# A change to a kernel

A Trainium2 kernel in raw Bass. Each change is traced through the code before it is run; then its result is given, and at the end why.

## The kernel

This version passes the check below. Lines that stand in the diff are not repeated here, as marked.

~~~python
from contextlib import ExitStack
import concourse.bass as bass
# ... lines 3 to 8 stand in the diff
AX = mybir.AxisListType
P = 128
B = 1024
T = B // P
S = 16
D = 16
Q = S * D
F = 39
K = 16
H = D
R = 8
GF = P // (2 * R)
G = -(-F // GF)
W = GF * R
HP = H // 2
# ... lines 24 to 64 stand in the diff
        def psum(name, shape, dt=F32):
            return ctx.enter_context(nc.psum_tensor(name, shape, dt))
# ... lines 67 to 76 stand in the diff
        alpha_r = sb("alpha_r", [P, 2, G, K])
        w_sb = sb("w_sb", [P, 2, H])
        hv_sb = sb("hv_sb", [P, 2])
        wbd = sb("wbd", [P, 2, H, K])
        a1_sb = sb("a1_sb", [W, 2, 2, P])
        a1t_sb = sb("a1t_sb", [P, 2, 2, P])
        coef = sb("coef", [P, G, HP, 2, K])
        w1_sb = sb("w1_sb", [P, 2, N1])
        w1d_sb = sb("w1d_sb", [DC, N1])
        w2_sb = sb("w2_sb", [P, M1, N2])
        w3_sb = sb("w3_sb", [P, M2])
# ... lines 88 to 97 stand in the diff
        z_sb = sb("z_sb", [P, 2, 2, P])
        h1_sb = sb("h1_sb", [P, M1, P])
        h2_sb = sb("h2_sb", [P, M2, P])
        y_sb = sb("y_sb", [P, T])
        xp = [psum(f"xp{i}", [P, HP, P]) for i in range(2)]
        ep = psum("ep", [P, 4, P])
# ... lines 104 to 121 stand in the diff
        a1_done = sem("a1_done")
        a1_copied = sem("a1_copied")
        a1t_done = sem("a1t_done")
# ... lines 125 to 134 stand in the diff
        z_done = sem("z_done")
        z_ready = sem("z_ready")
        h1_done = sem("h1_done")
        h1_ready = sem("h1_ready")
        h2_done = sem("h2_done")
        h2_ready = sem("h2_ready")
# ... lines 141 to 154 stand in the diff
            sp.dma_start(x0_sb[:, 2:T, :], x0_v[:, 2:T, :]).then_inc(s_x0[1], 16)
            sp.dma_start(w1_sb[:], w_top1_z.rearrange("(q p) n -> p q n", p=P)).then_inc(s_w1, 16)
            sp.dma_start(w1d_sb[:], w_top1_d).then_inc(s_w1, 16)
            sp.dma_start(dense_sb[:], dense_t).then_inc(s_w1, 16)
            sp.dma_start(b1_sb[:], b_top1).then_inc(s_w1, 16)
            sp.dma_start(w2_sb[:], w_top2.rearrange("(m p) n -> p m n", p=P)).then_inc(s_w2, 16)
            sp.dma_start(w3_sb[:], w_top3).then_inc(s_w2, 16)
            sp.dma_start(b2_sb[:], b_top2).then_inc(s_w2, 16)
            sp.wait_ge(y_ready, T)
            sp.dma_start(out.rearrange("(p t) o -> p (t o)", t=T), y_sb[:]).then_inc(s_out, 16)
# ... lines 165 to 241 stand in the diff
                                            coef[:, g, pair, :, :].rearrange("p h k -> p (h k)"),
# ... lines 243 to 265 stand in the diff
                                                start=(k == 0), stop=(k == M1 - 1))
                last.then_inc(h2_done, 1)
            def layer3(t):
                pe.wait_ge(h2_ready, t + 1)
                for k in range(M2):
# ... lines 271 to 303 stand in the diff
            steps = [0]
            def step(ins):
# ... lines 306 to 317 stand in the diff
                last = nc.vector.scalar_tensor_tensor(
                    out=wbd[:, dh, :, :], in0=w_sb[:, dh, :].unsqueeze(2).broadcast_to([P, H, K]),
# ... lines 320 to 337 stand in the diff
                s = (slot + g) % 2
# ... lines 339 to 351 stand in the diff
        def _(act):
# ... lines 353 to 360 stand in the diff
                for dh in range(2):
# ... lines 362 to 369 stand in the diff
                last.then_inc(coef_ready, 1)
            def repeat_x0(t, slot, gs):
                for g in gs:
                    if g == 0 and isinstance(t, int) and t < 3:
                        act.wait_ge(s_x0[min(t, 2) // 2], 16)
                    if g == 0 and not (isinstance(t, int) and t < 2):
                        act.wait_ge(xt_done, (t - 1) * G)
                    n = min(GF, F - g * GF)
                    src = x0_sb[:, bass.ds(t, 1), g * GF * H:(g * GF + n) * H]
# ... lines 379 to 405 stand in the diff
            def relu1(t):
                act.wait_ge(h1_done, t + 1)
                for m in range(M1):
                    last = nc.scalar.activation(h1_sb[:, m, :], hp1[:, m, :], ACT.Relu, bias=b1_sb[:, m:m + 1])
                last.then_inc(h1_ready, 1)
            def relu2(t):
                act.wait_ge(h2_done, t + 1)
                for m in range(M2):
                    last = nc.scalar.activation(h2_sb[:, m, :], h2_ps[:, m, :], ACT.Relu, bias=b2_sb[:, m:m + 1])
                last.then_inc(h2_ready, 1)
            def copy_y(t):
# ... lines 417 to 446 stand in the diff
            copy_y(T - 1)
def kernel(**inputs):
    import numpy as np
    import ml_dtypes
    import concourse.bacc as bacc
    from concourse.bass_utils import run_bass_kernel_spmd as run
    nc = bacc.Bacc("TRN2", target_bir_lowering=False, num_devices=1)
    arrays = {}
    def give(name, a):
        a = np.ascontiguousarray(a)
        arrays["in_" + name] = a
        return nc.dram_tensor("in_" + name, a.shape, mybir.dt.from_np(a.dtype), kind="ExternalInput").ap()
    dense = np.asarray(inputs["dense_ctx"])
    w_top1 = np.asarray(inputs["W_top1"])
    ids = give("ids", inputs["ids"])
    tables = [give(f"tbl_{f}", inputs[f"tbl_{f}"]) for f in range(S)]
    x0 = give("r_x0", inputs["r_x0"])
    w_top1_z = give("w_top1_z", w_top1[0:K * H].reshape(K, H, N1).transpose(1, 0, 2).reshape(K * H, N1))
    w_top1_d = give("w_top1_d", w_top1[K * H:])
    b_top1 = give("b_top1", np.asarray(inputs["b_top1"]).reshape(M1, P).T)
    w_top2 = give("w_top2", inputs["W_top2"])
    b_top2 = give("b_top2", np.asarray(inputs["b_top2"]).reshape(M2, P).T)
    w_top3 = give("w_top3", np.asarray(inputs["W_top3"]).reshape(M2, P).T)
    dense_t = give("dense_t", dense.reshape(P, T, DC).transpose(2, 1, 0).reshape(DC, B))
    w_dk = give("w_dk", np.asarray(inputs["L0_rec_w"]).transpose(2, 0, 1).reshape(D * K, H))
    hv_dk = give("hv_dk", np.asarray(inputs["L0_rec_hv"])[:, :, 0].T.reshape(2, P).T)
# ... lines 473 to 479 stand in the diff
    i = np.arange(GF)[None, None, None, :, None]
# ... lines 481 to 494 stand in the diff
~~~

## The check

Each version is built for the chip and then run in the instruction-level simulator with its race detector on. The run must end, and the outputs must be finite and agree with the reference within bounds. A version can fail by a data race, a semaphore race, a deadlock, NaN or inf, wrong values, a read of memory that it has not written, or a refusal by the build. The simulator fills memory that was never written with NaN and refuses most reads of bytes that still belong to an earlier tile.

## Change 1, to the kernel above

~~~diff
--- before.py
+++ after.py
@@ -3,6 +3,7 @@
 from concourse import mybir
 F32 = mybir.dt.float32
 BF16 = mybir.dt.bfloat16
+F16 = mybir.dt.float16
 I32 = mybir.dt.int32
 ALU = mybir.AluOpType
 ACT = mybir.ActivationFunctionType
@@ -24,41 +25,37 @@
 N1, N2 = 512, 256
 M1, M2 = N1 // P, N2 // P
 DC = 16
-EPAD = 272
-def windows():
+EPAD = Q + 2 * R
+GA = 3
+FIELDS_A = 10
+LP = 125
+LMAX = 10
+T2 = T // 2
+HB = T2 * P
+def window_grid():
     width = S * K
-    starts = []
-    for i in range(F):
-        first, last = width * i // F, (width * i + width - 1) // F
-        starts.append((max(0, last - R + 1), min(first, Q - R)))
-    return starts
-def window_runs():
-    bounds = windows()
-    runs, i = [], 0
-    while i < F:
-        best = (1, 1, bounds[i][0], 0)
-        for q0 in range(bounds[i][0], bounds[i][1] + 1):
-            for step in (6, 7):
-                n = 0
-                while i + n < F:
-                    q = q0 + 13 * (n // 2) + step * (n % 2)
-                    if not bounds[i + n][0] <= q <= bounds[i + n][1]:
-                        break
-                    n += 1
-                n -= n % 2
-                if n > best[0]:
-                    best = (n, n // 2, q0, step)
-        runs.append((i, best[1], best[2], best[3], best[0]))
-        i += best[0]
-    return runs
-def window_starts():
-    starts = []
-    for field, pairs, q0, step, n in window_runs():
-        starts += [q0 + 13 * (m // 2) + step * (m % 2) for m in range(n)]
-    return starts
+    grid = []
+    for g in range(G):
+        fields = range(g * GF, min((g + 1) * GF, F))
+        bounds = [(max(0, (width * i + width - 1) // F - R + 1), width * i // F) for i in fields]
+        fits = [(q0, step) for q0 in range(bounds[0][0], bounds[0][1] + 1) for step in (6, 7)
+                if all(lo <= q0 + 13 * (n // 2) + step * (n % 2) <= hi for n, (lo, hi) in enumerate(bounds))]
+        grid.append(fits[0])
+    return grid
+GRID = window_grid()
+assert GRID[GA][0] >= FIELDS_A * D - R and GRID[GA - 1][0] + 13 * 3 + 7 + R <= FIELDS_A * D
+def small_tables(rows):
+    return [(f, n // LP) for f, n in enumerate(rows) if n % LP == 0 and n <= LP * LMAX]
 def tower(nc, ids, tables, x0, w_top1_z, w_top1_d, b_top1, w_top2, b_top2, w_top3, dense_t,
-          w_dk, hv_dk, alpha, meets, consts, out):
-    runs = window_runs()
+          w_dk, hv_dk, alpha, meets, consts, small, out):
+    NS = len(small)
+    AT = [sum(j for f, j in small[:n]) for n in range(NS + 1)]
+    SLOTS = AT[NS]
+    large = [f for f in range(S) if f not in [f for f, j in small]]
+    large_a = [f for f in large if f < FIELDS_A]
+    large_b = [f for f in large if f >= FIELDS_A]
+    late = [[n for n in (2 * t, 2 * t + 1) if n < NS] for t in range(3)]
+    assert sum(len(n) for n in late) == NS
     with ExitStack() as ctx:
         def sb(name, shape, dt=F32):
             return ctx.enter_context(nc.sbuf_tensor(name, shape, dt))
@@ -67,10 +64,12 @@
         def sem(name):
             return ctx.enter_context(nc.semaphore(name))
         ids_sb = sb("ids_sb", [P, T, S], I32)
-        cst = sb("cst", [P, P + K + 2])
+        ids_f = sb("ids_f", [P, T, S])
+        cst = sb("cst", [P, P + K + 2 + SLOTS])
         ident = cst[:, 0:P]
         same_k = cst[:, P:P + K]
         of_h = cst[:, P + K:P + K + 2]
+        slot_row = cst[:, P + K + 2:]
         meets_sb = sb("meets_sb", [P, G, D, W], BF16)
         alpha_sb = sb("alpha_sb", [P, G, K])
         alpha3 = sb("alpha3", [P, G, 3, K], BF16)
@@ -88,10 +87,14 @@
         b1_sb = sb("b1_sb", [P, M1])
         b2_sb = sb("b2_sb", [P, M2])
         dense_sb = sb("dense_sb", [DC, B])
+        tab_sb = sb("tab_sb", [LP, SLOTS, D])
+        tab3 = sb("tab3", [LP, SLOTS, 3, D], BF16)
+        tab_r = sb("tab_r", [LP, SLOTS, D])
+        ids_bc = sb("ids_bc", [LP, NS, B], F16)
+        onehot = sb("onehot", [LP, SLOTS, HB], BF16)
         x0_sb = sb("x0_sb", [P, T, F * H])
         x_rep = sb("x_rep", [P, 2, G, H, GF, R])
-        e_sb = sb("e_sb", [P, 2, EPAD])
-        e_win = sb("e_win", [P, 2, G * W])
+        e_sb = sb("e_sb", [P, T, EPAD])
         e_both = sb("e_both", [P, 2, G, 2, W])
         et_sb = sb("et_sb", [P, 2, G, P])
         x_sb = sb("x_sb", [P, 2, HP, P])
@@ -104,18 +107,28 @@
         hp1 = psum("hp1", [P, M1, P])
         zp = psum("zp", [P, 4, P])
         mp = psum("mp", [P, 4, P])
-        e4_ps, y_ps, h2_ps = mp[:, 0, :], mp[:, 1, 0:1], mp[:, 2:4, :]
+        y_ps, h2_ps = ep[:, GA, 0:1], mp[:, 2:4, :]
         s_ids = sem("s_ids")
-        s_pad = sem("s_pad")
-        rep_pad = sem("rep_pad")
         s_cst = sem("s_cst")
         s_meets = sem("s_meets")
         s_alpha = sem("s_alpha")
         s_w = sem("s_w")
+        s_tab = sem("s_tab")
         s_w1 = sem("s_w1")
         s_w2 = sem("s_w2")
         s_x0 = [sem("s_x0_0"), sem("s_x0_1")]
-        s_e = [sem("s_e_0"), sem("s_e_1")]
+        s_ea = [sem("s_ea_0"), sem("s_ea_1")]
+        s_eb = [sem("s_eb_0"), sem("s_eb_1")]
+        e_pad = sem("e_pad")
+        rep_pad = sem("rep_pad")
+        ids_cast = sem("ids_cast")
+        bc_done = sem("bc_done")
+        bc_copied = sem("bc_copied")
+        tab_step = sem("tab_step")
+        tab_ready = sem("tab_ready")
+        oh_ready = sem("oh_ready")
+        oh_done = sem("oh_done")
+        oh_taken = sem("oh_taken")
         split_step = sem("split_step")
         alpha_split = sem("alpha_split")
         wbd_ready = sem("wbd_ready")
@@ -125,10 +138,12 @@
         a1t_copied = sem("a1t_copied")
         coef_done = sem("coef_done")
         coef_ready = sem("coef_ready")
-        act_step = sem("act_step")
-        win_ready = sem("win_ready")
-        et_done = sem("et_done")
-        et_ready = sem("et_ready")
+        wina_ready = sem("wina_ready")
+        winb_ready = sem("winb_ready")
+        eta_done = sem("eta_done")
+        etb_done = sem("etb_done")
+        eta_ready = sem("eta_ready")
+        etb_ready = sem("etb_ready")
         rep_ready = sem("rep_ready")
         xt_done = sem("xt_done")
         x_ready = sem("x_ready")
@@ -141,14 +156,24 @@
         y_done = sem("y_done")
         y_ready = sem("y_ready")
         s_out = sem("s_out")
-        def a1_bank(g, dh):
-            bank = xp[g % 2][0:W, 4 * dh:4 * dh + 4, :].rearrange("p c b -> p (c b)")
-            return bank[:, 0:8 * 3 * K].rearrange("p (d s k) -> p d s k", s=3, k=K)
+        def flat(bank):
+            return bank.rearrange("p a b -> p (a b)")
+        def a1_bank(dh):
+            return flat([zp, mp][dh][0:W])[:, 0:8 * 3 * K].rearrange("p (d s k) -> p d s k", s=3, k=K)
+        def bc_bank(half):
+            return xp[0][:, 4 * half:4 * half + 4, :]
+        def oh_bank(half, n):
+            bank = xp[1][:, 4 * (n % 2):4 * (n % 2) + 4, :] if half == 0 else hp1[:]
+            at = 0 if half == 0 else T2 * 3 * D * (n % 2)
+            return flat(bank)[:, at:at + T2 * 3 * D].rearrange("p (t s d) -> p t s d", s=3, d=D)
         block = ctx.enter_context(nc.Block())
         @block.sync
         def _(sp):
             sp.dma_start(ids_sb[:], ids.rearrange("(p t) f -> p t f", t=T)).then_inc(s_ids, 16)
             sp.dma_start(alpha_sb[:], alpha.rearrange("(g n) k -> n g k", n=P)).then_inc(s_alpha, 16)
+            for n, (f, j) in enumerate(small):
+                sp.dma_start(tab_sb[:, AT[n]:AT[n + 1], :],
+                             tables[f].rearrange("(p j) d -> p j d", j=j)).then_inc(s_tab, 16)
             sp.dma_start(meets_sb[:], meets).then_inc(s_meets, 16)
             x0_v = x0.rearrange("(p t) i h -> p t (i h)", t=T)
             sp.dma_start(x0_sb[:, 0:2, :], x0_v[:, 0:2, :]).then_inc(s_x0[0], 16)
@@ -165,77 +190,105 @@
             sp.wait_ge(s_out, 16)
         @block.gpsimd
         def _(pool):
-            nc.gpsimd.memset(e_win[:, :, F * R:], 0.0).then_inc(s_pad, 1)
+            nc.gpsimd.memset(e_sb[:, :, Q:], 0.0).then_inc(e_pad, 1)
             nc.gpsimd.memset(x_rep[:, :, G - 1, :, F - (G - 1) * GF:, :], 0.0).then_inc(rep_pad, 1)
             pool.wait_ge(s_ids, 16)
             for t in range(T):
-                if t >= 2:
-                    pool.wait_ge(win_ready, t - 1)
-                for f in range(S):
-                    pool.indirect_dma_start(e_sb[:, t % 2, f * D:(f + 1) * D], None, tables[f],
-                                            bass.IndirectOffsetOnAxis(ids_sb[:, t, f:f + 1], 0)).then_inc(s_e[t % 2], 16)
+                for s_e, fields in ((s_ea, large_a), (s_eb, large_b)):
+                    if t >= 2:
+                        pool.wait_ge(s_e[t % 2], 16 * len(fields) * (t // 2))
+                    for f in fields:
+                        pool.indirect_dma_start(e_sb[:, t, f * D:(f + 1) * D], None, tables[f],
+                                                bass.IndirectOffsetOnAxis(ids_sb[:, t, f:f + 1], 0))\
+                            .then_inc(s_e[t % 2], 16)
         @block.tensor
         def _(pe):
+            def spread_ids(n):
+                f = small[n][0]
+                for half in range(2):
+                    if n >= 1:
+                        pe.wait_ge(bc_copied, 2 * (n - 1) + half + 1)
+                    for c in range(T2):
+                        last = nc.tensor.transpose(bc_bank(half)[:, c, :],
+                                                   ids_f[:, T2 * half + c, f:f + 1].broadcast_to([P, P]), ident)
+                    last.then_inc(bc_done, 1)
+            def look_up(half, n):
+                pe.wait_ge(oh_ready, half * NS + n + 1)
+                if half == 0 and n >= 2:
+                    pe.wait_ge(oh_taken, n - 1)
+                for c in range(T2):
+                    for j in range(AT[n], AT[n + 1]):
+                        last = nc.tensor.matmul(oh_bank(half, n)[:, c, :, :], onehot[:, j, c * P:(c + 1) * P],
+                                                tab3[:, j, :, :], start=(j == AT[n]), stop=(j == AT[n + 1] - 1))
+                last.then_inc(oh_done, 1)
             def a1(g):
-                if g >= 2:
-                    pe.wait_ge(a1_copied, g - 1)
+                if g >= 1:
+                    pe.wait_ge(a1_copied, g)
                 for d in range(D):
-                    last = nc.tensor.matmul(a1_bank(g, d // 8)[:, d % 8, :, :], meets_sb[:, g, d, :],
+                    last = nc.tensor.matmul(a1_bank(d // 8)[:, d % 8, :, :], meets_sb[:, g, d, :],
                                             alpha3[:, g, :, :], start=True, stop=True)
                 last.then_inc(a1_done, 1)
-            def a1t_and_coef(g):
+            def a1_turn(g):
                 pe.wait_ge(a1_copied, g + 1)
                 if g >= 1:
                     pe.wait_ge(a1t_copied, g)
                 for dh in range(2):
                     last = nc.tensor.transpose(ep[:, dh, 0:W], a1_sb[:, g % 2, dh, :], ident[0:W, 0:W])
                 last.then_inc(a1t_done, 1)
+            def coefficients(g):
                 pe.wait_ge(a1t_copied, g + 1)
                 if g >= 1:
                     pe.wait_ge(coef_ready, g)
                 for dh in range(2):
-                    last = nc.tensor.matmul(hp1[:, 0:2, :].rearrange("p a b -> p (a b)"),
-                                            a1t_sb[:, g % 2, dh, :], wbd[:, dh, :, :],
+                    last = nc.tensor.matmul(flat(hp1[:, 0:2, :]), a1t_sb[:, g % 2, dh, :], wbd[:, dh, :, :],
                                             start=(dh == 0), stop=(dh == 1))
                 last.then_inc(coef_done, 1)
+            pe.wait_ge(s_cst, 16)
+            pe.wait_ge(ids_cast, 1)
+            spread_ids(0)
+            spread_ids(1)
             pe.wait_ge(s_meets, 16)
             pe.wait_ge(alpha_split, 1)
-            a1(0)
-            pe.wait_ge(s_cst, 16)
+            pe.wait_ge(tab_ready, 1)
             pe.wait_ge(wbd_ready, 1)
-            for g in range(G):
-                if g + 1 < G:
-                    a1(g + 1)
-                a1t_and_coef(g)
-            pe.wait_ge(a1_copied, G)
-            pe.wait_ge(coef_ready, G)
-            pe.wait_ge(s_w1, 64)
-            pe.wait_ge(s_w2, 48)
+            for n in range(max(NS, G + 1)):
+                if n < G:
+                    a1(n)
+                if n < NS:
+                    look_up(0, n)
+                if n < G:
+                    a1_turn(n)
+                if n + 2 < NS:
+                    spread_ids(n + 2)
+                if n < G:
+                    coefficients(n)
+            pe.wait_ge(bc_copied, 2 * NS)
+            pe.wait_ge(oh_taken, NS)
             def x0_turn(t, slot, g):
                 pe.wait_ge(rep_ready, t * G + g + 1)
                 if not (isinstance(t, int) and t == 0 and g < 2):
                     pe.wait_ge(x_ready, t * G + (g - 1))
-                if isinstance(t, int) and t == 0 and g < 2:
-                    pe.wait_ge(a1_copied, G)
                 for pair in range(HP):
                     last = nc.tensor.transpose(
                         xp[(slot + g) % 2][:, pair, :],
                         x_rep[:, slot, g, 2 * pair:2 * pair + 2, :, :].rearrange("p h i r -> p (h i r)"), ident)
                 last.then_inc(xt_done, 1)
-            def window_turn(t, slot):
-                pe.wait_ge(win_ready, t + 1)
-                if not (isinstance(t, int) and t == 0):
-                    pe.wait_ge(et_ready, 2 * t)
-                if not (isinstance(t, int) and t == 0):
-                    pe.wait_ge(z_ready, t)
-                for g in range(G):
-                    dst = ep[:, g, :] if g < 4 else e4_ps
-                    last = nc.tensor.transpose(dst, e_both[:, slot, g, :, :].rearrange("p h w -> p (h w)"), ident)
-                last.then_inc(et_done, 1)
+            def windows_a(t, slot):
+                pe.wait_ge(wina_ready, t + 1)
+                if not (isinstance(t, int) and t < 2):
+                    pe.wait_ge(y_ready, t - 1)
+                for g in range(GA):
+                    last = nc.tensor.transpose(ep[:, g, :], e_both[:, slot, g, :, :].rearrange("p h w -> p (h w)"),
+                                               ident)
+                last.then_inc(eta_done, 1)
+            def windows_b(t, slot):
+                pe.wait_ge(winb_ready, t + 1)
+                for g in range(GA, G):
+                    last = nc.tensor.transpose(mp[:, g - GA, :],
+                                               e_both[:, slot, g, :, :].rearrange("p h w -> p (h w)"), ident)
+                last.then_inc(etb_done, 1)
             def z_sum(t, slot, g):
                 pe.wait_ge(x_ready, t * G + g + 1)
-                if g == 0 and not (isinstance(t, int) and t == 0):
-                    pe.wait_ge(z_ready, t)
                 for pair in range(HP):
                     zh, c = pair // 4, pair % 4
                     last = nc.tensor.matmul(zp[32 * c:32 * c + 32, zh, :],
@@ -243,23 +296,19 @@
                                             x_sb[:, (slot + g) % 2, pair, :],
                                             start=(g == 0 and zh == 0), stop=(g == G - 1), skip_group_check=True)
                 last.then_inc(z_done, 1)
-            def layer1(t, slot, ms):
-                if 0 in ms:
-                    pe.wait_ge(z_ready, t + 1)
-                for m in ms:
+            def layer1(t, slot):
+                pe.wait_ge(z_ready, t + 1)
+                for m in range(M1):
                     cols = slice(m * P, (m + 1) * P)
                     nc.tensor.matmul(hp1[:, m, :], w1_sb[:, 0, cols], z_sb[:, slot, 0, :], start=True, stop=False)
                     nc.tensor.matmul(hp1[:, m, :], w1_sb[:, 1, cols], z_sb[:, slot, 1, :], start=False, stop=False)
                     last = nc.tensor.matmul(hp1[:, m, :], w1d_sb[:, cols], dense_sb[:, bass.ds(t * P, P)],
                                             start=False, stop=True)
-                if M1 - 1 in ms:
-                    last.then_inc(h1_done, 1)
-            def layer2(t):
+                last.then_inc(h1_done, 1)
+            def layer2(t, windows=True):
                 pe.wait_ge(h1_ready, t + 1)
-                if isinstance(t, int) and t == T - 1:
-                    pe.wait_ge(y_ready, t)
-                else:
-                    pe.wait_ge(et_ready, 2 * (t + 2))
+                if windows:
+                    pe.wait_ge(etb_ready, t + 2)
                 for m in range(M2):
                     for k in range(M1):
                         last = nc.tensor.matmul(h2_ps[:, m, :], w2_sb[:, k, m * P:(m + 1) * P], h1_sb[:, k, :],
@@ -271,33 +320,49 @@
                     last = nc.tensor.matmul(y_ps, h2_sb[:, k, :], w3_sb[:, k:k + 1],
                                             start=(k == 0), stop=(k == M2 - 1))
                 last.then_inc(y_done, 1)
-            def chunk(t, slot, first=False):
-                x0_turn(t, slot, 0)
-                x0_turn(t, slot, 1)
-                window_turn(t, slot)
+            def chunk(t, slot, first=False, last=False, looked_up=0):
+                windows_a(t, slot)
                 if not first:
-                    layer1(t - 1, 1 - slot, [0, 1])
+                    if looked_up:
+                        pe.wait_ge(oh_taken, looked_up)
+                    layer1(t - 1, 1 - slot)
+                windows_b(t, slot)
                 z_sum(t, slot, 0)
                 x0_turn(t, slot, 2)
-                if not first:
-                    layer1(t - 1, 1 - slot, [2, 3])
                 z_sum(t, slot, 1)
                 x0_turn(t, slot, 3)
                 z_sum(t, slot, 2)
                 x0_turn(t, slot, 4)
                 if not first:
                     layer2(t - 1)
+                if isinstance(t, int) and t < len(late):
+                    if first:
+                        pe.wait_ge(coef_ready, G)
+                    for n in late[t]:
+                        look_up(1, n)
                 z_sum(t, slot, 3)
+                if not last:
+                    x0_turn(t + 1, 1 - slot, 0)
                 z_sum(t, slot, 4)
+                if not last:
+                    x0_turn(t + 1, 1 - slot, 1)
                 if not first:
                     layer3(t - 1)
+            x0_turn(0, 0, 0)
+            x0_turn(0, 0, 1)
+            pe.wait_ge(coef_ready, G)
+            pe.wait_ge(s_w1, 64)
+            pe.wait_ge(s_w2, 48)
             chunk(0, 0, first=True)
-            with pe.Fori(0, T // 2 - 1) as i:
-                chunk(2 * i + 1, 1)
-                chunk(2 * i + 2, 0)
-            chunk(T - 1, 1)
-            layer1(T - 1, 1, [0, 1, 2, 3])
-            layer2(T - 1)
+            chunk(1, 1, looked_up=NS + sum(len(n) for n in late[:1]))
+            chunk(2, 0, looked_up=NS + sum(len(n) for n in late[:2]))
+            pe.wait_ge(oh_taken, 2 * NS)
+            with pe.Fori(0, 2) as i:
+                chunk(2 * i + 3, 1)
+                chunk(2 * i + 4, 0)
+            chunk(T - 1, 1, last=True)
+            layer1(T - 1, 1)
+            layer2(T - 1, windows=False)
             layer3(T - 1)
         @block.vector
         def _(dve):
@@ -306,12 +371,28 @@
                 steps[0] += 1
                 ins.then_inc(split_step, 1)
                 dve.wait_ge(split_step, steps[0])
+            def make_onehots(half, n):
+                if half == 0:
+                    dve.wait_ge(bc_copied, 2 * n + 1)
+                else:
+                    dve.wait_ge(oh_done, n + 1)
+                    dve.wait_ge(bc_copied, 2 * n + 2)
+                for j in range(AT[n], AT[n + 1]):
+                    last = nc.vector.tensor_scalar(onehot[:, j, :], ids_bc[:, n, half * HB:(half + 1) * HB],
+                                                   slot_row[0:LP, j:j + 1], None, ALU.is_equal)
+                last.then_inc(oh_ready, 1)
+            def take_rows(half, n):
+                dve.wait_ge(oh_done, half * NS + n + 1)
+                f = small[n][0]
+                nc.vector.tensor_reduce(e_sb[:, T2 * half:T2 * (half + 1), f * D:(f + 1) * D],
+                                        oh_bank(half, n).rearrange("p t s d -> p t d s"),
+                                        AX.X, ALU.add).then_inc(oh_taken, 1)
             dve.wait_ge(s_alpha, 16)
             step(nc.vector.tensor_copy(alpha3[:, :, 0, :], alpha_sb[:]))
             step(nc.vector.tensor_tensor(alpha_r[:, 0], alpha_sb[:], alpha3[:, :, 0, :], ALU.subtract))
             step(nc.vector.tensor_copy(alpha3[:, :, 1, :], alpha_r[:, 0]))
-            step(nc.vector.tensor_tensor(alpha_r[:, 1], alpha_r[:, 0], alpha3[:, :, 1, :], ALU.subtract))
-            nc.vector.tensor_copy(alpha3[:, :, 2, :], alpha_r[:, 1]).then_inc(alpha_split, 1)
+            nc.vector.tensor_tensor(alpha3[:, :, 2, :], alpha_r[:, 0], alpha3[:, :, 1, :], ALU.subtract)\
+              .then_inc(alpha_split, 1)
             dve.wait_ge(s_w, 32)
             dve.wait_ge(s_cst, 16)
             for dh in range(2):
@@ -320,18 +401,31 @@
                     scalar=hv_sb[:, dh:dh + 1], in1=same_k.unsqueeze(1).broadcast_to([P, H, K]),
                     op0=ALU.mult, op1=ALU.mult)
             last.then_inc(wbd_ready, 1)
-            for g in range(G):
-                dve.wait_ge(a1_done, g + 1)
-                if g >= 2:
-                    dve.wait_ge(a1t_done, g - 1)
-                for dh in range(2):
-                    last = nc.vector.tensor_reduce(
-                        a1_sb[:, g % 2, dh, :].rearrange("p (d k) -> p d k", k=K),
-                        a1_bank(g, dh).rearrange("p d s k -> p d k s"), AX.X, ALU.add)
-                last.then_inc(a1_copied, 1)
+            dve.wait_ge(tab_step, 1)
+            nc.vector.tensor_tensor(tab_r[:], tab_sb[:], tab3[:, :, 0, :], ALU.subtract).then_inc(tab_step, 1)
+            for n in range(max(NS, G)):
+                if n < NS:
+                    make_onehots(0, n)
+                if n == 0:
+                    dve.wait_ge(tab_step, 3)
+                    nc.vector.tensor_tensor(tab3[:, :, 2, :], tab_r[:], tab3[:, :, 1, :], ALU.subtract)\
+                      .then_inc(tab_ready, 1)
+                if n < G:
+                    dve.wait_ge(a1_done, n + 1)
+                    if n >= 2:
+                        dve.wait_ge(a1t_done, n - 1)
+                    for dh in range(2):
+                        last = nc.vector.tensor_reduce(
+                            a1_sb[:, n % 2, dh, :].rearrange("p (d k) -> p d k", k=K),
+                            a1_bank(dh).rearrange("p d s k -> p d k s"), AX.X, ALU.add)
+                    last.then_inc(a1_copied, 1)
+                if n < NS:
+                    take_rows(0, n)
             def products(t, slot, g, first=False):
                 if g == 0:
-                    dve.wait_ge(et_ready, 2 * (t + 1))
+                    dve.wait_ge(eta_ready, t + 1)
+                if g == GA:
+                    dve.wait_ge(etb_ready, t + 1)
                 dve.wait_ge(xt_done, t * G + g + 1)
                 if not (first and g < 2):
                     dve.wait_ge(z_done, t * G + (g - 1))
@@ -339,13 +433,19 @@
                 nc.vector.tensor_tensor(
                     x_sb[:, s, :, :], xp[s][:],
                     et_sb[:, slot, g, :].unsqueeze(1).broadcast_to([P, HP, P]), ALU.mult).then_inc(x_ready, 1)
-            for g in range(G):
-                products(0, 0, g, first=True)
-            with dve.Fori(0, T // 2 - 1) as i:
+            for t in range(3):
                 for g in range(G):
-                    products(2 * i + 1, 1, g)
+                    products(t, t % 2, g, first=(t == 0))
+                    if g % 2 == 0 and g // 2 < len(late[t]):
+                        make_onehots(1, late[t][g // 2])
+                    if g == 3:
+                        for n in late[t]:
+                            take_rows(1, n)
+            with dve.Fori(0, 2) as i:
                 for g in range(G):
-                    products(2 * i + 2, 0, g)
+                    products(2 * i + 3, 1, g)
+                for g in range(G):
+                    products(2 * i + 4, 0, g)
             for g in range(G):
                 products(T - 1, 1, g)
         @block.scalar
@@ -353,8 +453,12 @@
             act.dma_start(cst[:], consts).then_inc(s_cst, 16)
             act.dma_start(w_sb[:], w_dk.rearrange("(q p) h -> p q h", p=P)).then_inc(s_w, 16)
             act.dma_start(hv_sb[:], hv_dk).then_inc(s_w, 16)
-            act.wait_ge(s_cst, 16)
-            for g in range(G):
+            def copy_ids(n):
+                for half in range(2):
+                    act.wait_ge(bc_done, 2 * n + half + 1)
+                    nc.scalar.copy(ids_bc[:, n, half * HB:(half + 1) * HB],
+                                   flat(bc_bank(half)[0:LP])).then_inc(bc_copied, 1)
+            def copy_a1t(g):
                 act.wait_ge(a1t_done, g + 1)
                 if g >= 2:
                     act.wait_ge(coef_done, g - 1)
@@ -362,8 +466,9 @@
                     last = nc.scalar.copy(a1t_sb[:, g % 2, dh, :].rearrange("p (h w) -> p h w", h=2),
                                           ep[:, dh, 0:W].unsqueeze(1).broadcast_to([P, 2, W]))
                 last.then_inc(a1t_copied, 1)
+            def copy_coefficients(g):
                 act.wait_ge(coef_done, g + 1)
-                found = hp1[:, 0:2, :].rearrange("p a b -> p (a b)").rearrange("p (c h k) -> p c h k", h=2, k=K)
+                found = flat(hp1[:, 0:2, :]).rearrange("p (c h k) -> p c h k", h=2, k=K)
                 for h in range(2):
                     last = nc.scalar.activation(coef[:, g, :, h, :], found[:, :, h, :], ACT.Copy,
                                                 scale=of_h[:, h:h + 1])
@@ -379,27 +484,27 @@
                     nc.scalar.copy(x_rep[:, slot, g, :, 0:n, :],
                                    src.rearrange("p t (i h) -> p (t h) i", h=H).unsqueeze(3)
                                    .broadcast_to([P, H, n, R])).then_inc(rep_ready, 1)
-            def take_windows(t, slot, uses):
-                act.wait_ge(s_e[slot], 16 * S * (uses + 1))
-                if not (isinstance(t, int) and t < 2):
-                    act.wait_ge(et_done, t - 1)
-                for field, pairs, q0, stp, n in runs:
-                    base = e_sb[:, slot, q0:q0 + R]
-                    dst = e_win[:, slot, field * R:(field + n) * R]
-                    if n == 1:
-                        last = nc.scalar.copy(dst, base)
-                    else:
-                        src = bass.AP(tensor=base.tensor, offset=base.offset,
-                                      ap=[base.ap[0], [13, pairs], [stp, 2], [1, R]])
-                        last = nc.scalar.copy(dst.rearrange("p (j m r) -> p j m r", m=2, r=R), src)
-                last.then_inc(act_step, 1)
-                act.wait_ge(act_step, t + 1)
-                nc.scalar.copy(e_both[:, slot], e_win[:, slot, :].rearrange("p (g w) -> p g w", w=W)
-                               .unsqueeze(2).broadcast_to([P, G, 2, W])).then_inc(win_ready, 1)
-            def copy_windows(t, slot):
-                act.wait_ge(et_done, t + 1)
-                nc.scalar.copy(et_sb[:, slot, 0:4, :], ep[:]).then_inc(et_ready, 1)
-                nc.scalar.copy(et_sb[:, slot, G - 1, :], mp[:, 0, :]).then_inc(et_ready, 1)
+            def take_windows(t, slot, gs):
+                for g in gs:
+                    q0, stp = GRID[g]
+                    base = e_sb[:, bass.ds(t, 1), q0:q0 + R]
+                    src = bass.AP(tensor=base.tensor, offset=base.offset,
+                                  ap=[base.ap[0], [0, 2], [13, GF // 2], [stp, 2], [1, R]])
+                    last = nc.scalar.copy(e_both[:, slot, g, :, :].rearrange("p h (j m r) -> p h j m r", m=2, r=R),
+                                          src)
+                return last
+            def windows_a(t, slot, uses):
+                act.wait_ge(s_ea[slot], 16 * len(large_a) * (uses + 1))
+                take_windows(t, slot, range(GA)).then_inc(wina_ready, 1)
+            def windows_b(t, slot, uses):
+                act.wait_ge(s_eb[slot], 16 * len(large_b) * (uses + 1))
+                take_windows(t, slot, range(GA, G)).then_inc(winb_ready, 1)
+            def copy_a(t, slot):
+                act.wait_ge(eta_done, t + 1)
+                nc.scalar.copy(et_sb[:, slot, 0:GA, :], ep[:, 0:GA, :]).then_inc(eta_ready, 1)
+            def copy_b(t, slot):
+                act.wait_ge(etb_done, t + 1)
+                nc.scalar.copy(et_sb[:, slot, GA:G, :], mp[:, 0:G - GA, :]).then_inc(etb_ready, 1)
             def copy_z(t, slot):
                 act.wait_ge(z_done, (t + 1) * G)
                 nc.scalar.copy(z_sb[:, slot, :, :], zp[:, 0:2, :]).then_inc(z_ready, 1)
@@ -417,30 +522,53 @@
                 act.wait_ge(y_done, t + 1)
                 nc.scalar.copy(y_sb[:, bass.ds(t, 1)], y_ps).then_inc(y_ready, 1)
             def chunk(t, slot, uses, first=False, last=False):
-                copy_windows(t, slot)
+                copy_a(t, slot)
+                windows_b(t, slot, uses)
+                copy_b(t, slot)
                 if not last:
                     repeat_x0(t + 1, 1 - slot, [0, 1])
                 if not first:
                     relu1(t - 1)
                 if not last:
-                    repeat_x0(t + 1, 1 - slot, [2, 3, 4])
+                    repeat_x0(t + 1, 1 - slot, [2, 3])
                 if not first:
                     relu2(t - 1)
                 if not last:
-                    take_windows(t + 1, 1 - slot, uses + slot)
+                    repeat_x0(t + 1, 1 - slot, [4])
+                    windows_a(t + 1, 1 - slot, uses + slot)
+                copy_z(t, slot)
                 if not first:
                     copy_y(t - 1)
-                copy_z(t, slot)
+            act.wait_ge(s_ids, 16)
+            nc.scalar.copy(ids_f[:], ids_sb[:]).then_inc(ids_cast, 1)
+            act.wait_ge(s_tab, 16 * NS)
+            nc.scalar.copy(tab3[:, :, 0, :], tab_sb[:]).then_inc(tab_step, 1)
+            copy_ids(0)
+            act.wait_ge(tab_step, 2)
+            nc.scalar.copy(tab3[:, :, 1, :], tab_r[:]).then_inc(tab_step, 1)
+            copy_ids(1)
+            act.wait_ge(rep_pad, 1)
+            act.wait_ge(s_cst, 16)
+            for n in range(max(NS, G)):
+                if n < G:
+                    copy_a1t(n)
+                    repeat_x0(0, 0, [n])
+                if n + 2 < NS:
+                    copy_ids(n + 2)
+                if n < G:
+                    copy_coefficients(n)
             act.wait_ge(s_w1, 64)
             act.wait_ge(s_w2, 48)
-            act.wait_ge(s_pad, 1)
-            act.wait_ge(rep_pad, 1)
-            repeat_x0(0, 0, range(G))
-            take_windows(0, 0, 0)
+            act.wait_ge(e_pad, 1)
+            act.wait_ge(oh_taken, NS)
+            windows_a(0, 0, 0)
             chunk(0, 0, 0, first=True)
-            with act.Fori(0, T // 2 - 1) as i:
-                chunk(2 * i + 1, 1, i)
-                chunk(2 * i + 2, 0, i + 1)
+            chunk(1, 1, 0)
+            chunk(2, 0, 1)
+            act.wait_ge(oh_taken, 2 * NS)
+            with act.Fori(0, 2) as i:
+                chunk(2 * i + 3, 1, i + 1)
+                chunk(2 * i + 4, 0, i + 2)
             chunk(T - 1, 1, T // 2 - 1, last=True)
             relu1(T - 1)
             relu2(T - 1)
@@ -473,7 +601,8 @@
     alpha_rows = np.zeros((G * P, K), np.float32)
     alpha_rows[0:S * F] = np.asarray(inputs["L0_rec_alpha"])
     alpha = give("alpha", alpha_rows)
-    starts = np.array(window_starts())
+    small = small_tables([inputs[f"tbl_{f}"].shape[0] for f in range(S)])
+    starts = np.array([q0 + 13 * (m // 2) + step * (m % 2) for q0, step in GRID for m in range(GF)])
     n = np.arange(P)[:, None, None, None, None]
     g = np.arange(G)[None, :, None, None, None]
     d = np.arange(D)[None, None, :, None, None]
@@ -481,14 +610,15 @@
     r = np.arange(R)[None, None, None, None, :]
     field = g * GF + i
     flat = D * (g * P + n) + d
-    meet = (n // S == i) & (field < F) & (flat // F == starts[np.minimum(field, F - 1)] + r)
+    meet = (n // S == i) & (field < F) & (flat // F == starts[field] + r)
     meets = give("meets", meet.reshape(P, G, D, W).astype(ml_dtypes.bfloat16))
     p = np.arange(P)[:, None]
     of_h = p // W == np.arange(2)[None, :]
+    rows = [p * j + np.arange(j)[None, :] for f, j in small]
     consts = give("consts", np.concatenate(
-        [np.eye(P), p % K == np.arange(K)[None, :], of_h], axis=1).astype(np.float32))
+        [np.eye(P), p % K == np.arange(K)[None, :], of_h] + rows, axis=1).astype(np.float32))
     out = nc.dram_tensor("out_y", (B, 1), F32, kind="ExternalOutput").ap()
     tower(nc, ids, tables, x0, w_top1_z, w_top1_d, b_top1, w_top2, b_top2, w_top3, dense_t,
-          w_dk, hv_dk, alpha, meets, consts, out)
+          w_dk, hv_dk, alpha, meets, consts, small, out)
     result = run(nc, [arrays], core_ids=[0])
     return result.results[0]["out_y"]
~~~

### Trace

1. The hunks, in order.
   - Constants: `F16` and `EPAD = Q + 2*R` (272, as before). `window_runs` gives way to `GRID`, one (q0, step) per group. `small_tables` picks tables with j*125 rows, j ≤ 10.
   - Buffers: `ids_f`, `cst` with SLOTS more columns, `tab_sb`, `tab3`, `tab_r`, `ids_bc` (fp16), `onehot` (bf16), and `e_sb` now [P,T,272]. `e_win` goes.
   - PSUM: `y_ps` moves to `ep[:,3,0:1]`. `a1_bank` moves to `zp`/`mp`, `bc_bank` is the halves of `xp[0]`, and `oh_bank` is `xp[1]` for half 0 and `hp1` for half 1.
   - Semaphores: `s_ea`/`s_eb`, `bc_*`, `tab_*`, `oh_*`, and A/B versions of the window semaphores.
   - Sync loads the small tables. Pool gathers only the large ones.
   - PE adds `spread_ids` and `look_up` and splits the windows in two.
   - DVE adds `make_onehots` and `take_rows`.
   - ACT adds `copy_ids`, the table splits and the direct window copies.
   - Host: `rows` in consts, and `starts` from `GRID`.

2. Values of the one-hot lookup. `p * j + arange(j)` matches the load `"(p j) d -> p j d"`. Ids stay below 1250, exact in fp16. The PE transposes a broadcast id column, so column half*HB + c*128+p of `ids_bc` holds the id of token (p, T2*half+c). `onehot[:, j, c*P:(c+1)*P]` against `tab3[:, j]` (125 x 48) gives [128,3,16], and `take_rows` adds the three bf16 parts. The indices agree with `e_sb[:, t, f*D:]`.

3. Does the table split race? `tab_step` runs ACT 1 (tab3 part 0), DVE `wait_ge(tab_step, 1)` then 2, ACT `wait_ge(tab_step, 2)` then 3, DVE `wait_ge(tab_step, 3)`. Every increment is ordered behind the previous one, so each wait has one meaning. PE waits `tab_ready` before reading `tab3`. Closed.

4. Gather counts. Pool at t=2 waits `16*len(fields)*1` on slot 0 before increments of the same parity. ACT's `windows_a(2,0,uses=1)` waits 2*16*len. At t=7, `uses`=3 waits 4*16*len. The wait cannot be met by a later tile's gathers. Windows B may begin at column 152, in field 9, but ACT has already waited `s_ea` for that t in windows A. The pad columns 256..271 are covered by `e_pad`.

5. When do the small fields exist? Tiles 0..3 need half 0: `act.wait_ge(oh_taken, NS)` stands before `windows_a(0,0,0)`. Tile 4 is first read in `chunk(2*i+3)` at i=0 through `windows_a(t+1)`, after `act.wait_ge(oh_taken, 2*NS)`. Nothing unwritten is read.

6. Prologue deadlock? `spread_ids(1)` needs `bc_copied` 1 and 2 from `copy_ids(0)`, which stands before ACT's wait on `tab_step` 2. PE's `tab_ready` needs DVE after `make_onehots(0,0)`, which needs `bc_copied` 1. Trip 0 then goes a1(0), look_up(0,0), a1_turn(0) behind DVE's `a1_copied` 1; `spread_ids(2)` needs `copy_ids(1)`, which ACT has issued before its loop. ACT's `copy_a1t(0)` and `copy_coefficients(0)` follow PE's order. No cycle appears.

7. Steady-state order. In chunk t, `windows_b` on ACT precedes `copy_b` and `repeat_x0`; PE asks for `winb_ready` t+1 after layer1(t-1), whose `z_ready` t came at the end of the previous ACT chunk. `x0_turn(t+1,0)` needs `rep_ready` (t+1)*G+1 and `x_ready` (t+1)*G-1, that is products g=3, which precedes. DVE at t<3: onehots at g=0 and g=2, products g=3, then `take_rows`. PE's lookups come after `x0_turn(t,4)` (needs x_ready tG+3) and before z_sum 3, and products g=3 needs only xt_done tG+4 and z_done tG+2. No cycle.

8. PSUM by bank. The Trainium skill's PSUM page says two engines on one bank and quadrant at once collide even at disjoint columns, so each bank needs a semaphore order.
   - `zp`/`mp` for a1: `pe.wait_ge(a1_copied, g)` orders them, and windows come after `a1_copied` G.
   - `xp[0]`: `spread_ids` waits on `bc_copied` per half, and each half is its own bank.
   - `xp[1]`, half 0: slices 4*(n%2) of 128 fp32 columns are separate 2 KiB banks, and n ≥ 2 waits `oh_taken` n-1.
   - `ep`: `windows_a(t)` waits `y_ready` t-1; layer3(t-1) waits `h2_ready`, which follows `copy_a(t)` on ACT.
   - `mp`: layer2(t-1) waits `etb_ready` t+1, and the next `windows_b` comes after layer3's `h2_ready`.

9. `hp1`, half 1. `at = ... T2 * 3 * D * (n % 2)` gives offsets 0 and 192, so n even uses columns 0..191 and n odd 192..383. `hp1` is [P,4,128] fp32, 2048 bytes: one bank. Both parities share bank and all quadrants. What keeps DVE's read of n even apart from PE's write of n odd?

10. Run by hand, t=1, `late[1]` = [2,3]. PE: `look_up(1,2)` waits `oh_ready` NS+3, writes columns 0..191, increments `oh_done` to NS+3. Its guard `if half == 0 and n >= 2` does not apply to half 1. `look_up(1,3)` then waits only `oh_ready` NS+4, which DVE gave after products g=2. DVE after products g=3: `take_rows(1,2)` waits `oh_done` NS+3 and reads `hp1` columns 0..191. PE never waits `oh_taken` NS+3 before writing columns 192..383, and DVE never waits `oh_done` NS+4 before reading. Nothing orders them.

11. Can timing hide it? In chunk 1 the lookups stand behind `layer2(0)`, which waits on ACT's `h1_ready`, so DVE may already be waiting in `take_rows(1,2)`. Then the read starts as PE issues 4*j more matmuls into the same bank. In chunk 0 the pair (0,1) has the same hole; products g=3 may or may not cover it. Data columns are disjoint, and start flags clear only bits of groups already finished, so values alone would be right; the fault is the bank conflict. It needs two small tables in one `late` entry. The table sizes are in the reference, not printed, but the machinery of pairs and `max(NS, G + 1)` suggests several.

12. Is a bank-only hazard material in this kernel? The removed `pe.wait_ge(y_ready, t)` before layer2(T-1) ordered `mp[:,2:4]` against `mp[:,1,0:1]`, disjoint columns of one bank, which only a bank rule explains.

13. Operands. The window copy has partition plus four free dims ([0,2],[13,4],[stp,2],[1,8]); the SBUF page's step/count pairs with a separate channel count fit four. `base.offset` under `Fori` carries a dynamic t into a hand-built AP; whether it survives rests on the builder and is left open. PSUM writes by PE are fp32, and GpSimd touches only SBUF.

14. Forecast: the first fault should be the unordered PE write and DVE read in `hp1`'s single bank between `look_up(1, odd)` and `take_rows(1, even)`. The dynamic offset in the window copy is a weaker doubt. A race report over a PSUM bank is expected.

Verdict before the run: it fails with a data race (chance of passing: 27 in 100).

### Result

The version failed with a data race.

~~~text
PsumBankConflict: PSUM bank conflict (core 0): DVE READ(hp1) and the earlier PE WRITE(hp1) both use PSUM bank 5, partitions 0-31, and nothing orders them: the earlier instruction is PE instruction #499 and engine DVE is only synchronized with PE instructions through #473.
Prior Instruction I-899 :  PE Matmult out=[dt.float32@hp1_set+336:[[512, 128], [1, 48]]] in=[dt.bfloat16@tab3_set+528:[[2592, 125], [1, 48]], dt.bfloat16@onehot_set+6016:[[27648, 125], [1, 128]]] start_tensor_calc=False stop_tensor_calc=False tile_size=(128, 128) tile_position=(0, 0) 
Current Instruction I-1950 : DVE TensorReduce wait:S[oh_done]>=7 out=[dt.float32@e_sb_set+1088:[[2176, 128], [272, 4], [1, 16]]] in=[dt.float32@hp1_set:[[512, 128], [48, 4], [1, 16], [16, 3]]] op=AluOpType.add axis=AxisListType.X  update:S[oh_taken]++1
~~~

## Trying a fix

Steps 9 to 11 found it. The message shows the pair (0, 1): `oh_done` 7 with output row 4, column 0 is `take_rows(1, 0)`, so `NS` is 6; `hp1_set+336` is 192 + 3*48, `look_up(1, 1)`. The read must wait for the pair's last lookup.

~~~diff
--- before.py
+++ after.py
@@ -383,5 +383,5 @@
                 last.then_inc(oh_ready, 1)
             def take_rows(half, n):
-                dve.wait_ge(oh_done, half * NS + n + 1)
+                dve.wait_ge(oh_done, n + 1 if half == 0 else NS + min(n // 2 * 2 + 2, NS))
                 f = small[n][0]
                 nc.vector.tensor_reduce(e_sb[:, T2 * half:T2 * (half + 1), f * D:(f + 1) * D],
~~~

Both reads of a pair now follow both writes, and `layer1` or the wait for `2 * NS` holds the bank until they end. No cycle appears: DVE issues both one-hots by g=2, and PE's lookups precede `z_sum(t, slot, 3)`. Half 0 keeps its counts and separate banks. Later chunks have not been reached by the run, so the dynamic `base.offset` in the looped window copies remains the main risk. Chance of passing: 80 in 100.

The patched version passed the check.

The patched version passed the check, so the order it adds is enough for the check; it was not run on a chip. It cures the fault: in half 1 both lookups of a pair finish before either read. "The read must wait for the pair's last lookup" is too strong. `look_up(1, n)` could instead wait for `oh_taken` NS + n.

## Why change 1 failed

The Trainium skill's PSUM page gives the deciding rule: a PE write and a VectorE read in one bank and quadrant at the same time raise `PSUM_COLLISION`, disjoint columns included. Before the change `hp1` held only the coefficients and layer 1, ordered by `coef_ready` and `h1_ready`. By that page a colliding read mostly gets wrong data, so a chip's result could be wrong whenever the two overlap; it was not run there.

The trace in hindsight. The forecast of the trace was right, and steps 9 to 11 reached the cause. Step 10 followed the pair 2 and 3 of chunk 1; the reported pair is 0 and 1 of chunk 0, which step 11 also names.

Step 7 is false in "products g=3 needs only xt_done tG+4 and z_done tG+2". There g equals `GA`, so it also waits for `etb_ready` t+1. That comes from `copy_b(t)` after PE's `windows_b(t)`, which stands before the lookups, so the finding of no cycle still holds.

Step 11 inferred several small tables without the sizes, and the message bears it out. The dynamic `base.offset` left open in step 13 stands unchanged in the patched version, which passed, so the builder accepts it.

To carry over. When a change packs two producer and consumer pairs into one PSUM bank and quadrant, even at disjoint columns, check that every access there by one engine, read or write, is ordered against every access by another engine, not only against those of its own pair.
